# A change to a kernel

A Trainium2 kernel in Tile for eight cores. Each change is traced through the code before it is run; then its result is given, and at the end why.

## The inputs

From the reference program:

~~~python
kernel_name = 'mk_seq_postln_d1_jaxref_r4_711e97'
~~~

The reference program's inputs, by name, type and shape, before any split over the cores:

~~~text
L0_attn_x: bfloat16 [2, 2048, 256]
L0_attn_Wq: bfloat16 [256, 512]
L0_attn_Wk: bfloat16 [256, 512]
L0_attn_Wv: bfloat16 [256, 256]
L0_attn_Wo: bfloat16 [256, 256]
L0_attn_lambda_q1: bfloat16 [16]
L0_attn_lambda_k1: bfloat16 [16]
L0_attn_lambda_q2: bfloat16 [16]
L0_attn_lambda_k2: bfloat16 [16]
L0_attn_gamma: bfloat16 [256]
L0_attn_beta: bfloat16 [256]
L0_ffn_rn_g: bfloat16 [256]
L0_ffn_rn_b: bfloat16 [256]
L0_ffn_router_w: bfloat16 [8, 256]
L0_ffn_router_b: bfloat16 [8]
L0_ffn_ln_g: bfloat16 [8, 256]
L0_ffn_ln_b: bfloat16 [8, 256]
L0_ffn_w1: bfloat16 [8, 256, 1024]
L0_ffn_b1: bfloat16 [8, 1024]
L0_ffn_w2: bfloat16 [8, 1024, 256]
L0_ffn_b2: bfloat16 [8, 256]
~~~

## The kernel

This version passes the check below.

~~~python
import math
import numpy as np
import concourse.bass as bass
import concourse.tile as tile
from concourse import mybir
F32 = mybir.dt.float32
BF = mybir.dt.bfloat16
I32 = mybir.dt.int32
U32 = mybir.dt.uint32
ALU = mybir.AluOpType
ACT = mybir.ActivationFunctionType
AX = mybir.AxisListType
PSUM = bass.MemoryType.PSUM
N_CORES = 8
B, S, D, H, E, I = 2, 2048, 256, 16, 8, 1024
HD = 16
QN = 512
NB = 4
KT = 16
CH = 3
EPS = 1e-5
LAMBDA_INIT = 0.8 - 0.6 * math.exp(-0.3 * 11)
def input_shard_spec():
    return {"L0_attn_x": ("core_a", None, None)}
def kernel(tc: tile.TileContext, ins: dict, outs: list) -> None:
    nc = tc.nc
    x = ins["L0_attn_x"]
    out = outs[0]
    g = {k.replace("L0_attn_", "").replace("L0_ffn_", ""): v for k, v in ins.items()}
    mask_np = np.zeros((128, 2), np.float32)
    for p in range(128):
        mask_np[p, (p // 16) % 2] = 1.0
    mask_d = nc.inline_tensor(mask_np, name="mask_c")
    sel_np = np.zeros((E, E, 128), np.float32)
    for e in range(E):
        sel_np[e, e, :] = 1.0 / 256.0
    sel_d = nc.inline_tensor(sel_np, name="sel_c")
    ind_np = np.zeros((128, 8), np.float32)
    for p in range(128):
        ind_np[p, p // 16] = 1.0
    ind_d = nc.inline_tensor(ind_np, name="ind_c")
    iota_d = nc.inline_tensor(np.tile(np.arange(8, dtype=np.float32), (128, 1)), name="iota_c")
    from contextlib import ExitStack
    with ExitStack() as st:
        cp = st.enter_context(tc.tile_pool(name="const", bufs=1))
        wp = st.enter_context(tc.tile_pool(name="work", bufs=2))
        pp = st.enter_context(tc.tile_pool(name="probs", bufs=4))
        psb = st.enter_context(tc.tile_pool(name="psb", bufs=1, space=PSUM))
        psa = st.enter_context(tc.tile_pool(name="psa", bufs=1, space=PSUM))
        psm = st.enter_context(tc.tile_pool(name="psm", bufs=1, space=PSUM))
        early = ExitStack()
        ep = early.enter_context(tc.tile_pool(name="early", bufs=1))
        ew = early.enter_context(tc.tile_pool(name="earlyw", bufs=4))
        sp = early.enter_context(tc.tile_pool(name="slowp", bufs=2))
        bigc = [0]
        BANK = 2048
        def big(nm):
            o = bigc[0] % 2 * CH
            bigc[0] += 1
            return psb.tile([128, CH * 512], F32, name=nm, tag=f"big{o}", offset=o * BANK)
        def small(nm, nb):
            o = bigc[0] % 2 * CH
            if nb == 1:
                o += 2
            return psb.tile([128, nb * 512], F32, name=nm, tag=f"sm{o}", offset=o * BANK)
        def misc(shape, dt=F32, nm="misc"):
            return psm.tile(shape, dt, name=nm, tag="misc")
        def load_w(nm, cols, eng, pool):
            t = pool.tile([128, 2, cols], BF, name="w_" + nm)
            eng.dma_start(out=t[:], in_=g[nm][:, :].rearrange("(k p) c -> p k c", p=128))
            return t
        wk = load_w("Wk", 512, nc.scalar, ep)
        mask = cp.tile([128, 2], F32, name="mask")
        nc.scalar.dma_start(out=mask[:], in_=mask_d[:, :])
        wz = cp.tile([128, 512], BF, name="wz")
        nc.vector.memset(wz[:], 0.5)
        pid = nc.sync.partition_id()
        xg = []
        for j in range(4):
            t = ep.tile([128, 4, D], BF, name=f"xg{j}")
            off = ((pid + j) % 4) * 512
            nc.sync.dma_start(out=t[:], in_=x[0, bass.ds(off, 512), :].rearrange("(t p) d -> p t d", p=128))
            xg.append(t)
            if j == 0:
                wq = load_w("Wq", 512, nc.sync, ep)
                wv = load_w("Wv", 256, nc.sync, ep)
        identf = cp.tile([128, 128], F32, name="identf")
        nc.gpsimd.memset(identf[:], 0.0)
        nc.gpsimd.affine_select(out=identf[:], in_=identf[:], pattern=[[-1, 128]], compare_op=ALU.not_equal, fill=1.0, base=0, channel_multiplier=1)
        ident = cp.tile([128, 128], BF, name="ident")
        nc.vector.tensor_copy(out=ident[:], in_=identf[:])
        V = [cp.tile([128, 4, H, 32], BF, name=f"v{j}") for j in range(4)]
        for j in range(4):
            nc.gpsimd.memset(V[j][:], 0.0)
            nc.gpsimd.memset(V[j][:, :, :, HD:HD + 1], 1.0)
        ones = cp.tile([128, 128], BF, name="ones")
        nc.gpsimd.memset(ones[:], 1.0)
        nhalf = cp.tile([128, 2], F32, name="nhalf")
        nc.gpsimd.memset(nhalf[:], -0.5)
        econ = cp.tile([128, 1], F32, name="econ")
        nc.gpsimd.memset(econ[:], math.e)
        lam_in = cp.tile([128, 4, HD], BF, name="lam_in")
        for i, nm in enumerate(["lambda_q1", "lambda_k1", "lambda_q2", "lambda_k2"]):
            nc.sync.dma_start(out=lam_in[:, i, :], in_=g[nm][None, :].broadcast_to([128, HD]))
        ind = cp.tile([128, 8], BF, name="ind")
        nc.gpsimd.dma_start(out=ind[:], in_=ind_d[:, :])
        bet = cp.tile([128, D], BF, name="bet")
        nc.sync.dma_start(out=bet[:], in_=g["beta"][None, :].broadcast_to([128, D]))
        prm = cp.tile([32, D], BF, name="prm")
        nc.gpsimd.memset(prm[:], 0.0)
        nc.sync.dma_start(out=prm[0:8, :], in_=g["ln_g"][:, :])
        nc.sync.dma_start(out=prm[8:16, :], in_=g["ln_b"][:, :])
        nc.sync.dma_start(out=prm[16:24, :], in_=g["router_w"][:, :])
        nc.sync.dma_start(out=prm[24:25, :], in_=g["rn_g"][None, :])
        nc.sync.dma_start(out=prm[25:26, :], in_=g["rn_b"][None, :])
        gam = cp.tile([128, D], BF, name="gam")
        nc.sync.dma_start(out=gam[:], in_=g["gamma"][None, :].broadcast_to([128, D]))
        rb = cp.tile([128, E], BF, name="rb")
        nc.sync.dma_start(out=rb[:], in_=g["router_b"][None, :].broadcast_to([128, E]))
        wo = load_w("Wo", 256, nc.sync, cp)
        iota = cp.tile([128, 8], F32, name="iota")
        nc.sync.dma_start(out=iota[:], in_=iota_d[:, :])
        b1 = cp.tile([E, I], BF, name="b1")
        nc.sync.dma_start(out=b1[:], in_=g["b1"][:, :])
        sel = cp.tile([E, E, 128], BF, name="sel")
        nc.gpsimd.dma_start(out=sel[:], in_=sel_d[:, :, :])
        b2 = cp.tile([E, D], BF, name="b2")
        nc.sync.dma_start(out=b2[:], in_=g["b2"][:, :])
        w1 = []
        w2 = []
        for e in range(E):
            t = cp.tile([128, 2, I], BF, name=f"w1_{e}")
            nc.sync.dma_start(out=t[:], in_=g["w1"][e].rearrange("(k p) c -> p k c", p=128))
            w1.append(t)
        for e in range(E):
            t = cp.tile([128, 8, D], BF, name=f"w2_{e}")
            nc.sync.dma_start(out=t[:], in_=g["w2"][e].rearrange("(i p) d -> p i d", p=128))
            w2.append(t)
        xT = [ep.tile([128, 2, 512], BF, name=f"xT{j}") for j in range(4)]
        xb = cp.tile([128, NB, D], F32, name="xb")
        KTt = [[cp.tile([128, 512], BF, name=f"kt{m}_{j}") for j in range(4)] for m in range(4)]
        QZ = [cp.tile([128, 2, QN], BF, name=f"qz{m}") for m in range(4)]
        def transpose_x(j, split=False):
            ps = misc([128, 2, 512], BF, "xt_ps")
            for t in range(4):
                for k in range(2):
                    nc.tensor.transpose(ps[:, k, t * 128:(t + 1) * 128], xg[j][:, t, k * 128:(k + 1) * 128], ident[:])
            nc.vector.tensor_copy(out=xT[j][:], in_=ps[:])
        def q_mm(ps, m, c0, c1):
            for k in range(2):
                nc.tensor.matmul(ps, lhsT=wq[:, k, m * 128:(m + 1) * 128], rhs=xT[0][:, k, c0:c1], start=(k == 0), stop=(k == 1))
        def q_proj(m, c0, c1, ps):
            q_mm(ps, m, c0, c1)
            for s in range(2):
                nc.vector.tensor_scalar(out=QZ[m][:, s, c0:c1], in0=ps, scalar1=mask[:, s:s + 1], scalar2=None, op0=ALU.mult)
        def k_proj(ps, m, j, eng=None):
            for k in range(2):
                nc.tensor.matmul(ps, lhsT=wk[:, k, m * 128:(m + 1) * 128], rhs=xT[j][:, k, :], start=(k == 0), stop=(k == 1))
            if eng is None:
                nc.vector.tensor_copy(out=KTt[m][j][:], in_=ps)
            else:
                nc.scalar.copy(out=KTt[m][j][:], in_=ps)
        def v_proj(ps, j, h, act=False):
            for t in range(2):
                for k in range(2):
                    nc.tensor.matmul(ps[:, t * 256:(t + 1) * 256], lhsT=xT[j][:, k, (2 * h + t) * 128:(2 * h + t + 1) * 128], rhs=wv[:, k, :],
                                     start=(k == 0 and t == 0), stop=(k == 1), skip_group_check=True)
            dst = V[j][:, 2 * h:2 * h + 2, :, 0:HD]
            src = ps.rearrange("p (t h d) -> p t h d", t=2, h=H)
            if act:
                nc.scalar.copy(out=dst, in_=src)
            else:
                nc.vector.tensor_copy(out=dst, in_=src)
        ET = mybir.EngineType
        st.enter_context(tc.manual_schedule(engines={ET.PE, ET.Activation, ET.DVE}))
        def warm(ps, n):
            for _ in range(n):
                nc.tensor.matmul(ps, lhsT=wz[:, 0:128], rhs=wz[:], start=True, stop=True, skip_group_check=True)
        wps = psa.tile([128, 512], F32, name="acc")
        warm(wps[:], 9)
        transpose_x(0)
        k_proj(big("k0_ps")[:, 0:512], 0, 0, eng="act")
        q_proj(0, 0, 128, wps[:, 0:128])
        def startup_piece(ci, ps):
            if ci == 0:
                v_proj(ps, 0, 0)
                transpose_x(1)
            elif ci == 1:
                v_proj(ps, 0, 1)
            elif ci == 2:
                k_proj(ps, 0, 1)
                transpose_x(2)
            elif ci == 3:
                v_proj(ps, 1, 0)
            elif ci == 4:
                v_proj(ps, 1, 1)
            elif ci == 5:
                k_proj(ps, 0, 2)
                transpose_x(3)
            elif ci == 6:
                v_proj(ps, 2, 0)
            elif ci == 7:
                v_proj(ps, 2, 1)
            elif ci == 8:
                k_proj(ps, 0, 3)
            elif ci == 9:
                v_proj(ps, 3, 0)
            elif ci == 10:
                v_proj(ps, 3, 1)
            elif ci == 11:
                q_proj(0, 128, 512, ps[:, 0:384])
            elif ci == 12:
                q_proj(1, 0, 512, ps)
        nlam = cp.tile([128, 1], F32, name="nlam")
        def lam_fn():
            prod = wp.tile([128, 2, HD], F32, name="lprod")
            lsum = wp.tile([128, 2], F32, name="lsum")
            lv = lam_in[:].rearrange("p (a b) d -> p a b d", a=2)
            nc.vector.tensor_tensor(out=prod[:], in0=lv[:, :, 0, :], in1=lv[:, :, 1, :], op=ALU.mult)
            nc.vector.tensor_reduce(out=lsum[:], in_=prod[:], axis=AX.X, op=ALU.add)
            nc.scalar.activation(out=lsum[:], in_=lsum[:], func=ACT.Exp)
            nc.vector.tensor_tensor(out=nlam[:], in0=lsum[:, 1:2], in1=lsum[:, 0:1], op=ALU.subtract)
            nc.vector.tensor_scalar(out=nlam[:], in0=nlam[:], scalar1=-LAMBDA_INIT, scalar2=None, op0=ALU.add)
        prmT = cp.tile([128, 2, 32], F32, name="prmT")
        dgb = cp.tile([128, 2, E], F32, name="dgb")
        rwT = cp.tile([128, 2, E], F32, name="rwT")
        rbias = cp.tile([128, E], F32, name="rbias")
        hold = {}
        def prep_params():
            ps = misc([128, 2, 32], BF, "prm_ps")
            for k in range(2):
                nc.tensor.transpose(ps[:, k, :], prm[:, k * 128:(k + 1) * 128], ident[0:32, 0:32])
            nc.vector.tensor_copy(out=prmT[:], in_=ps[:])
            nc.vector.tensor_tensor(out=dgb[:], in0=prmT[:, :, 8:16], in1=prmT[:, :, 0:8], op=ALU.subtract)
            nc.vector.tensor_scalar(out=dgb[:], in0=dgb[:], scalar1=1.0 / 256.0, scalar2=None, op0=ALU.mult)
            for k in range(2):
                nc.vector.tensor_scalar(out=rwT[:, k, :], in0=prmT[:, k, 16:24], scalar1=prmT[:, k, 24:25], scalar2=None, op0=ALU.mult)
            for k in range(2):
                bb = wp.tile([128, 128], F32, name="rnb_b")
                nc.vector.tensor_scalar(out=bb[:], in0=ones[:], scalar1=prmT[:, k, 25:26], scalar2=None, op0=ALU.mult)
                hold["rnb", k] = bb
        def prep_params2():
            ps = misc([128, E], F32, "rb_ps")
            for k in range(2):
                nc.tensor.matmul(ps[:], lhsT=hold["rnb", k][:], rhs=prmT[:, k, 16:24], start=(k == 0), stop=(k == 1))
            nc.vector.tensor_tensor(out=rbias[:], in0=ps[:], in1=rb[:], op=ALU.add)
            for b in range(NB):
                nc.gpsimd.tensor_tensor(out=xb[:, b, :], in0=xg[0][:, b, :], in1=bet[:], op=ALU.add)
        def prep_w1a(e):
            for k in range(2):
                bb = wp.tile([128, 128], BF, name=f"dgb_b{k}")
                nc.vector.tensor_scalar(out=bb[:], in0=ones[:], scalar1=dgb[:, k, e:e + 1], scalar2=None, op0=ALU.mult)
                hold["dgb", e, k] = bb
        def prep_w1(e, h):
            ps = misc([128, 512], F32, "beta_ps")
            for k in range(2):
                bb = hold["dgb", e, k]
                nc.tensor.matmul(ps[:], lhsT=bb[:], rhs=w1[e][:, k, h * 512:(h + 1) * 512], start=(k == 0), stop=False)
            nc.tensor.matmul(ps[:], lhsT=sel[:, e, :], rhs=b1[:, h * 512:(h + 1) * 512], start=False, stop=True)
            for k in range(2):
                sl = w1[e][:, k, h * 512:(h + 1) * 512]
                nc.vector.scalar_tensor_tensor(out=sl, in0=sl, scalar=prmT[:, k, e:e + 1], in1=ps[:], op0=ALU.mult, op1=ALU.add)
        def rsqrt(v, n):
            y = wp.tile([128, n], F32, name=f"rs_o{n}")
            nc.gpsimd.tensor_tensor(out=y[:], in0=v, in1=nhalf[:, 0:n], op=ALU.pow)
            return y[:]
        def stats(src):
            s6 = wp.tile([128, 6], F32, name="bn6")
            mv = wp.tile([128, 2], F32, name="bn2")
            nc.vector.bn_stats(out=s6[:], in_=src)
            nc.vector.bn_aggr(out=mv[:], in_=s6[:])
            return mv
        asb = [cp.tile([128, D], BF, name=f"asb{b}") for b in range(NB)]
        def fin_a(b, m, acc):
            asv = wp.tile([128, 256], F32, name="asv")
            nc.vector.tensor_copy(out=asv[:], in_=acc[:, 0:256])
            hold["asv", b, m] = asv
        def fin_b(b, m):
            asv = hold.pop(("asv", b, m))
            ps = misc([128, 2, 128], F32, "den_ps")
            for s in range(2):
                nc.tensor.transpose(ps[:, s, :], asv[:, s * 128:(s + 1) * 128], identf[:])
            av4 = ps[:].rearrange("p s (h d) -> p s h d", d=32)
            rec = wp.tile([128, 2, 4], F32, name="rec")
            nc.vector.reciprocal(out=rec[:], in_=av4[:, :, :, HD])
            nc.vector.tensor_scalar(out=rec[:, 1, :], in0=rec[:, 1, :], scalar1=nlam[:, 0:1], scalar2=None, op0=ALU.mult)
            tmp = wp.tile([128, 2, 4, HD], F32, name="atmp")
            nc.vector.tensor_tensor(out=tmp[:], in0=av4[:, :, :, 0:HD], in1=rec[:].unsqueeze(3).broadcast_to([128, 2, 4, HD]), op=ALU.mult)
            nc.vector.tensor_tensor(out=asb[b][:, m * 64:(m + 1) * 64].rearrange("p (a d) -> p a d", a=4), in0=tmp[:, 0], in1=tmp[:, 1], op=ALU.add)
            if b > 0:
                nc.vector.copy_predicated(out=asb[b][:, m * 64:(m + 1) * 64], mask=flag[:].broadcast_to([128, 64]), data=aslow[b][:, m * 64:(m + 1) * 64])
        GROUPS = [(0, 1), (2,), (3,)]
        GOF = {0: (0, 0), 1: (0, 1), 2: (1, 0), 3: (2, 0)}
        xnT = [cp.tile([128, 2, 128 * len(gr)], BF, name=f"xnT{i}") for i, gr in enumerate(GROUPS)]
        comb = [cp.tile([128, E], F32, name=f"comb{b}") for b in range(NB)]
        yac = [cp.tile([128, D], F32, name=f"yac{b}") for b in range(NB)]
        yout = [cp.tile([128, D], BF, name=f"yout{b}") for b in range(NB)]
        aslow = [cp.tile([128, D], BF, name=f"aslow{b}") for b in range(NB)]
        for b in range(NB):
            nc.gpsimd.memset(aslow[b][:], 0.0)
        red = cp.tile([8, 4, 8], F32, name="red")
        flag = cp.tile([128, 1], I32, name="flag")
        LIM = (4.0 * 60.0) ** 2
        def g_sq(m, j):
            srcs = [KTt[m][j][:]] if j < 4 else [QZ[m][:, s, :] for s in range(2)]
            for i, src in enumerate(srcs):
                sq = ew.tile([128, 512], BF, name="ksq")
                nc.gpsimd.tensor_tensor(out=sq[:], in0=src, in1=src, op=ALU.mult)
                hold["sq", m, j, i] = sq
        def g_sq2(m, j):
            ps = misc([8, 512], F32, "sq_ps")
            n = 1 if j < 4 else 2
            for i in range(n):
                nc.tensor.matmul(ps[:], lhsT=ind[:], rhs=hold["sq", m, j, i][:], start=(i == 0), stop=(i == n - 1))
            nc.vector.tensor_reduce(out=red[:, m, j:j + 1], in_=ps[:], axis=AX.X, op=ALU.max)
        def g_flag():
            bd = wp.tile([8, 4], F32, name="g_bd")
            nc.vector.tensor_reduce(out=bd[:], in_=red[:, :, 0:4], axis=AX.X, op=ALU.max)
            nc.vector.tensor_tensor(out=bd[:], in0=bd[:], in1=red[:, :, 4], op=ALU.mult)
            nc.vector.tensor_scalar(out=bd[:], in0=bd[:], scalar1=LIM, scalar2=None, op0=ALU.is_le)
            ok = wp.tile([8, 1], F32, name="g_ok")
            nc.vector.tensor_reduce(out=ok[:], in_=bd[:], axis=AX.X, op=ALU.min)
            nc.vector.tensor_scalar(out=ok[:], in0=ok[:], scalar1=-1.0, scalar2=1.0, op0=ALU.mult, op1=ALU.add)
            un = wp.tile([8, 128], BF, name="g_un")
            nc.vector.tensor_scalar(out=un[:], in0=ones[0:8, :], scalar1=ok[:, 0:1], scalar2=None, op0=ALU.mult)
            ps = misc([128, 1], F32, "fl_ps")
            nc.tensor.matmul(ps[:], lhsT=un[:], rhs=ones[0:8, 0:1], start=True, stop=True)
            nc.vector.tensor_copy(out=flag[:], in_=ps[:])
        def slow_head(ps, pt, b, m, hh, s, t0):
            rows = slice(32 * hh, 32 * hh + 32)
            h = m * 4 + hh
            qs = QZ[m][rows, s, b * 128:(b + 1) * 128]
            mx = sp.tile([128, 4], F32, name="sl_mx")
            for j in range(4):
                nc.tensor.matmul(ps[:, 0:512], lhsT=qs, rhs=KTt[m][j][rows, :], start=True, stop=True)
                nc.vector.tensor_reduce(out=mx[:, j:j + 1], in_=ps[:, 0:512], axis=AX.X, op=ALU.max)
            nm = sp.tile([128, 1], F32, name="sl_nm")
            nc.vector.tensor_reduce(out=nm[:], in_=mx[:], axis=AX.X, op=ALU.max)
            nc.vector.tensor_scalar(out=nm[:], in0=nm[:], scalar1=-0.25, scalar2=None, op0=ALU.mult)
            o = ps[:, 1024:1024 + 32]
            for j in range(4):
                nc.tensor.matmul(ps[:, 0:512], lhsT=qs, rhs=KTt[m][j][rows, :], start=True, stop=True)
                p = sp.tile([128, 512], BF, name="sl_p")
                nc.scalar.activation(out=p[:], in_=ps[:, 0:512], func=ACT.Exp, scale=0.25, bias=nm[:, 0:1])
                for t in range(4):
                    nc.tensor.transpose(pt[:, t * 128:(t + 1) * 128], p[:, t * 128:(t + 1) * 128], ident[:])
                pT = sp.tile([128, 512], BF, name="sl_pT")
                nc.vector.tensor_copy(out=pT[:], in_=pt[:])
                for t in range(4):
                    nc.tensor.matmul(o, lhsT=pT[:, t * 128:(t + 1) * 128], rhs=V[j][:, t, h, :], start=(j == 0 and t == 0), stop=(j == 3 and t == 3))
            r = sp.tile([128, 1], F32, name="sl_r")
            nc.vector.reciprocal(out=r[:], in_=ps[:, 1024 + HD:1024 + HD + 1])
            if s == 0:
                nc.vector.tensor_scalar(out=t0[:], in0=ps[:, 1024:1024 + HD], scalar1=r[:, 0:1], scalar2=None, op0=ALU.mult)
            else:
                nc.vector.tensor_scalar(out=r[:], in0=r[:], scalar1=nlam[:, 0:1], scalar2=None, op0=ALU.mult)
                nc.vector.scalar_tensor_tensor(out=aslow[b][:, h * HD:(h + 1) * HD], in0=ps[:, 1024:1024 + HD], scalar=r[:, 0:1], in1=t0[:],
                                               op0=ALU.mult, op1=ALU.add)
        def g_if():
            fv = nc.values_load(flag[0:1, 0:1], engines=[ET.PE, ET.Activation, ET.DVE])
            ps = big("sl_ps")
            pt = misc([128, 512], BF, "sl_pt")
            with tc.If(fv > 0):
                for b in range(NB):
                    for m in range(4):
                        for hh in range(4):
                            t0 = sp.tile([128, HD], F32, name="sl_t0")
                            for s in range(2):
                                slow_head(ps, pt, b, m, hh, s, t0)
        T = {}
        def p0(b):
            if b == 0:
                nc.vector.copy_predicated(out=asb[b][:], mask=flag[:].broadcast_to([128, D]), data=aslow[b][:])
            ps = misc([128, 2, 128], BF, "at_ps")
            for k in range(2):
                nc.tensor.transpose(ps[:, k, :], asb[b][:, k * 128:(k + 1) * 128], ident[:])
            aT = wp.tile([128, 2, 128], BF, name="aT")
            nc.vector.tensor_copy(out=aT[:], in_=ps[:])
            T[b] = [aT]
        def p1(b):
            aT, = T[b]
            ps = misc([128, D], F32, "wo_ps")
            for k in range(2):
                nc.tensor.matmul(ps[:], lhsT=aT[:, k, :], rhs=wo[:, k, :], start=(k == 0), stop=(k == 1))
            mv = stats(ps[:])
            ve = wp.tile([128, 1], F32, name="ve")
            nc.vector.tensor_scalar(out=ve[:], in0=mv[:, 1:2], scalar1=EPS, scalar2=None, op0=ALU.add)
            r = rsqrt(ve[:], 1)
            t = wp.tile([128, D], F32, name="ln_t")
            nc.vector.scalar_tensor_tensor(out=t[:], in0=ps[:], scalar=mv[:, 0:1], in1=gam[:], op0=ALU.subtract, op1=ALU.mult)
            y = wp.tile([128, D], F32, name="ln_y")
            nc.vector.scalar_tensor_tensor(out=y[:], in0=t[:], scalar=r, in1=xb[:, b, :], op0=ALU.mult, op1=ALU.add)
            mv = stats(y[:])
            vv = wp.tile([128, 2], F32, name="vv")
            nc.vector.tensor_scalar(out=vv[:, 0:1], in0=mv[:, 1:2], scalar1=1.0 + EPS, scalar2=EPS * EPS, op0=ALU.mult, op1=ALU.add)
            nc.vector.tensor_scalar(out=vv[:, 1:2], in0=mv[:, 1:2], scalar1=EPS, scalar2=None, op0=ALU.add)
            r = rsqrt(vv[:], 2)
            xn = wp.tile([128, D], F32, name="xn")
            nc.vector.tensor_scalar(out=xn[:], in0=y[:], scalar1=mv[:, 0:1], scalar2=r[:, 0:1], op0=ALU.subtract, op1=ALU.mult)
            hid = wp.tile([128, D], F32, name="hid")
            nc.gpsimd.tensor_scalar(out=hid[:], in0=y[:], scalar1=mv[:, 0:1], scalar2=r[:, 1:2], op0=ALU.subtract, op1=ALU.mult)
            T[b] = [xn, hid]
        def p2(b):
            xn, hid = T[b]
            gi, go = GOF[b]
            ps = misc([128, 2, 128], F32, "xn_ps")
            for k in range(2):
                nc.tensor.transpose(ps[:, k, :], xn[:, k * 128:(k + 1) * 128], identf[:])
            nc.vector.tensor_scalar(out=xnT[gi][:, :, go * 128:(go + 1) * 128], in0=ps[:], scalar1=1.0, scalar2=None, op0=ALU.add)
            xnf = wp.tile([128, 2, 128], F32, name="xnf")
            nc.vector.tensor_copy(out=xnf[:], in_=ps[:])
            T[b] = [xnf, hid]
        def p3(b):
            xnf, hid = T[b]
            ps = misc([128, E], F32, "lg_ps")
            for k in range(2):
                nc.tensor.matmul(ps[:], lhsT=xnf[:, k, :], rhs=rwT[:, k, :], start=(k == 0), stop=(k == 1))
            lg = wp.tile([128, E], F32, name="lg")
            nc.vector.tensor_tensor(out=lg[:], in0=ps[:], in1=rbias[:], op=ALU.add)
            mx = wp.tile([128, 8], F32, name="mx")
            nc.vector.max(out=mx[:], in_=lg[:])
            ww = wp.tile([128, 2], F32, name="ww")
            nc.vector.tensor_tensor(out=ww[:, 1:2], in0=mx[:, 1:2], in1=mx[:, 0:1], op=ALU.subtract)
            nc.gpsimd.tensor_tensor(out=ww[:, 1:2], in0=econ[:], in1=ww[:, 1:2], op=ALU.pow)
            ix = wp.tile([128, 8], U32, name="ix")
            nc.vector.max_index(out=ix[:], in_max=mx[:], in_values=lg[:])
            ixf = wp.tile([128, 8], F32, name="ixf")
            nc.vector.tensor_copy(out=ixf[:], in_=ix[:])
            T[b] = [hid, ww, ixf]
        def p4(b):
            hid, ww, ixf = T[b]
            nc.vector.tensor_scalar(out=ww[:, 0:1], in0=ww[:, 1:2], scalar1=1.0, scalar2=None, op0=ALU.add)
            nc.vector.reciprocal(out=ww[:, 0:1], in_=ww[:, 0:1])
            nc.vector.tensor_tensor(out=ww[:, 1:2], in0=ww[:, 1:2], in1=ww[:, 0:1], op=ALU.mult)
            c2 = wp.tile([128, 8], F32, name="c2")
            nc.vector.tensor_scalar(out=comb[b][:], in0=iota[:], scalar1=ixf[:, 0:1], scalar2=ww[:, 0:1], op0=ALU.is_equal, op1=ALU.mult)
            nc.vector.tensor_scalar(out=c2[:], in0=iota[:], scalar1=ixf[:, 1:2], scalar2=ww[:, 1:2], op0=ALU.is_equal, op1=ALU.mult)
            nc.vector.tensor_tensor(out=comb[b][:], in0=comb[b][:], in1=c2[:], op=ALU.add)
            cb = wp.tile([128, E], BF, name="cb")
            nc.vector.tensor_copy(out=cb[:], in_=comb[b][:])
            T[b] = [hid, cb]
        def p5(b):
            hid, cb = T[b]
            ps = misc([E, 128], BF, "ct_ps")
            nc.tensor.transpose(ps[:], cb[:], ident[:])
            cT = wp.tile([E, 128], BF, name="cT")
            nc.vector.tensor_copy(out=cT[:], in_=ps[:])
            T[b] = [hid, cT]
        def p6(b):
            hid, cT = T[b]
            ps = misc([128, D], F32, "b2_ps")
            nc.tensor.matmul(ps[:], lhsT=cT[:], rhs=b2[:], start=True, stop=True)
            nc.vector.tensor_tensor(out=yac[b][:], in0=ps[:], in1=hid[:], op=ALU.add)
        POST = [(p0, 0), (p1, 0), (p2, 4), (p3, 5), (p4, 6), (p5, 7), (p6, 7)]
        hg = {}
        def g1(gi, c0):
            w = 128 * len(GROUPS[gi])
            per = CH * 512 // w
            pb = 512 // w
            c1 = min(64, c0 + per)
            if gi == 0 and c0 == 0:
                early.close()
                hg["pool"] = st.enter_context(tc.tile_pool(name="hgp", bufs=1))
                hg[0] = hg["pool"].tile([128, 64, 256], BF, name="hG", tag="hG")
            if gi == 1 and c0 == 0:
                hg[1] = hg[2] = hg["pool"].tile([128, 64, 256], BF, name="hG2", tag="hG")
            G = hg[gi][:, :, 0:256] if gi == 0 else hg[gi][:].rearrange("p c (u t) -> p (c u) t", u=2)[:, (gi - 1) * 64:gi * 64, :]
            ps = big("g1_ps")
            for c in range(c0, c1):
                e, i = divmod(c, 8)
                for k in range(2):
                    nc.tensor.matmul(ps[:, (c - c0) * w:(c - c0 + 1) * w], lhsT=w1[e][:, k, i * 128:(i + 1) * 128],
                                     rhs=xnT[gi][:, k, :], start=(k == 0 and (c - c0) % pb == 0), stop=(k == 1), skip_group_check=True)
            nc.scalar.activation(out=G[:, c0:c1, :].rearrange("p c t -> p (c t)"), in_=ps[:, 0:(c1 - c0) * w], func=ACT.Gelu)
            return c1
        def g1_all(gi):
            c = 0
            while c < 64:
                c = g1(gi, c)
        g2ps = {}
        def g2(b, e, half, alt=False):
            gi, go = GOF[b]
            G = hg[gi]
            if half == 0:
                g2ps[b, e] = psa.tile([128, 512], F32, name="acc")[:, 0:D] if alt else misc([128, D], F32, "g2_ps")[:]
            ps = g2ps[b, e]
            for i in range(4 * half, 4 * half + 4):
                c = e * 8 + i
                lh = G[:, c, go * 128:(go + 1) * 128] if gi == 0 else G[:].rearrange("p c (u t) -> p (c u) t", u=2)[:, (gi - 1) * 64 + c, :]
                nc.tensor.matmul(ps, lhsT=lh, rhs=w2[e][:, i, :], start=(i == 0), stop=(i == 7))
            if half == 1:
                nc.vector.scalar_tensor_tensor(out=yac[b][:], in0=ps, scalar=comb[b][:, e:e + 1], in1=yac[b][:], op0=ALU.mult, op1=ALU.add)
        from concourse.kernels.custom_comms.mesh import tile_mesh_allgather_device
        of = out[:, :, :].rearrange("n s d -> (n s) d").rearrange("(r b p) d -> p r b d", p=128, b=NB)
        def final(b):
            mv = stats(yac[b][:])
            ve = wp.tile([128, 1], F32, name="ve2")
            nc.vector.tensor_scalar(out=ve[:], in0=mv[:, 1:2], scalar1=EPS, scalar2=None, op0=ALU.add)
            r = rsqrt(ve[:], 1)
            nc.vector.tensor_scalar(out=yout[b][:], in0=yac[b][:], scalar1=mv[:, 0:1], scalar2=r, op0=ALU.subtract, op1=ALU.mult)
            ev = cp.tile([128, N_CORES, D], BF, name="every", tag="every")
            tile_mesh_allgather_device(tc, ev[:], yout[b][:], "R p f -> S p R f", replica_groups=[list(range(N_CORES))])
            nc.sync.dma_start(out=of[:, :, b, :], in_=ev[:])
        banks = [(b, m, kp, hh) for b in range(NB) for m in range(4) for kp in range(KT // 2) for hh in range(4)]
        NST = 32
        chunks = [banks[i:i + 2] for i in range(0, NST, 2)] + [banks[i:i + CH] for i in range(NST, len(banks), CH)]
        accs = {}
        def qk(ci):
            st2 = ci * 2 < NST
            ps = small("s_ps", 2) if st2 else big("s_ps")
            pc = None
            if st2:
                pc = small("pc_ps", 1)
                bigc[0] += 1
            for r in range(2):
                for j, (b, m, kp, hh) in enumerate(chunks[ci]):
                    kt = 2 * kp + r
                    rows = slice(32 * hh, 32 * hh + 32)
                    nc.tensor.matmul(ps[:, j * 512 + r * 256:j * 512 + r * 256 + 256],
                                     lhsT=KTt[m][kt // 4][rows, (kt % 4) * 128:(kt % 4 + 1) * 128],
                                     rhs=QZ[m][rows, :, b * 128:(b + 1) * 128], start=True, stop=True, skip_group_check=True)
            if st2:
                startup_piece(ci, pc[:])
            return ps
        def exp(ci, ps):
            n = len(chunks[ci]) * 512
            p = pp.tile([128, CH * 512], BF, name="p_sb")
            nc.scalar.activation(out=p[:, 0:n], in_=ps[:, 0:n], func=ACT.Exp, scale=0.25)
            return p
        def av(ci, p):
            segs = []
            for j, (b, m, kp, hh) in enumerate(chunks[ci]):
                if not segs or segs[-1][0][1:3] != (b, m):
                    segs.append([])
                segs[-1].append((j, b, m, kp, hh))
            for seg in segs:
                av_seg(ci, p, seg)
        def av_seg(ci, p, seg):
            for r in range(2):
                for j, b, m, kp, hh in seg:
                    if (b, m) not in accs:
                        accs[(b, m)] = psa.tile([128, 512], F32, name="acc")
                    kt = 2 * kp + r
                    o = j * 512 + r * 256
                    nc.tensor.matmul(accs[(b, m)][32 * hh:32 * hh + 32, 0:256], lhsT=V[kt // 4][:, kt % 4, m * 4 + hh, :],
                                     rhs=p[:, o:o + 256], start=(kt == 0), stop=(kt == KT - 1), skip_group_check=True)
            for j, b, m, kp, hh in seg:
                if kp == KT // 2 - 1 and hh == 3:
                    fin_a(b, m, accs[(b, m)])
                    at(ci + 2, fin_b, b, m)
        work = {}
        def at(ci, fn, *a):
            work.setdefault(ci, []).append((fn, a))
        def k_late(m, j):
            k_proj(misc([128, 512], F32, "k_ps")[:], m, j)
        def q_late(m):
            q_proj(m, 0, 512, misc([128, 512], F32, "q_ps")[:])
        n0 = NST // 2
        used = set()
        def cof(bank):
            return bank // 2 if bank < NST else n0 + (bank - NST) // CH
        def job(t, *fns):
            while t in used:
                t += 1
            used.add(t)
            for f in fns:
                at(t, *f)
            return t
        for b in range(NB):
            for m in range(4):
                used.add(cof(b * 128 + m * 32 + 31) + 2)
        at(12, lam_fn)
        t = 8
        for m in range(1, 4):
            if m > 1:
                t = job(t + 1, (q_late, m))
            for j in range(4):
                t = job(t + 1, (k_late, m, j))
        t = job(t + 1, (prep_params,))
        t = job(t + 1, (prep_params2,))
        for i in range(20):
            t = job(t + 1, (g_sq2, i // 5, i % 5))
            at(t - 3, g_sq, i // 5, i % 5)
        t = job(t + 2, (g_flag,))
        at(t + 2, g_if)
        def post(b, t):
            t = job(t, (p0, b))
            t = job(t + 1, (p1, b))
            t = job(t + 4, (p2, b))
            t2 = job(t + 1, (p3, b))
            at(t2 + 1, p4, b)
            t3 = job(t2 + 2, (p5, b))
            t3 = job(t3 + 1, (p6, b))
            return t, t3
        fin = [cof(b * 128 + 127) + 3 for b in range(NB)]
        post(0, max(t + 3, fin[0]))
        tw = t + 3
        for e in range(E):
            at(tw, prep_w1a, e)
            for h in range(2):
                tw = job(tw + 1, (prep_w1, e, h))
        g1t, t = post(1, fin[1])
        g1t = max(g1t, tw) + 1
        pre = {g1t: [(g1_all, (0,))]}
        t = max(t, g1t) + 1
        for e in range(E):
            for bb in range(2):
                t = job(t, (g2, bb, e, 0), (g2, bb, e, 1)) + 2
        at(t, final, 0)
        at(t + 2, final, 1)
        post(2, fin[2])
        n = len(chunks)
        pend = []
        s_ps = qk(0)
        for ci in range(n):
            p = exp(ci, s_ps)
            pend.append((ci, p))
            if ci in pre:
                av(*pend.pop(0))
                for fn, a in pre[ci]:
                    fn(*a)
            if ci + 1 < n:
                s_ps = qk(ci + 1)
            if len(pend) > 1:
                av(*pend.pop(0))
            if ci in work:
                for fn, a in work.pop(ci):
                    fn(*a)
        L = NB - 1
        c = g1(1, 0)
        for pr in pend:
            av(*pr)
        c = g1(1, c)
        while work:
            for fn, a in work.pop(min(work)):
                fn(*a)
        p0(L)
        c = g1(1, c)
        p1(L)
        while c < 64:
            c = g1(1, c)
        g2(2, 0, 0, alt=True)
        g2(2, 0, 1)
        g2(2, 1, 0)
        g2(2, 1, 1)
        p2(L)
        c = g1(2, 0)
        p3(L)
        p4(L)
        c = g1(2, c)
        g2(2, 2, 0, alt=True)
        g2(2, 2, 1)
        p5(L)
        g2(2, 3, 0, alt=True)
        g2(2, 3, 1)
        p6(L)
        jobs = [(2, e) for e in range(4, E)] + [(L, e) for e in range(E)]
        i = 0
        while jobs or c < 64:
            if c < 64:
                c = g1(2, c)
            for _ in range(2):
                if jobs and (jobs[0][0] == 2 or jobs[0][1] * 8 + 8 <= c - 12 or c == 64):
                    b, e = jobs.pop(0)
                    g2(b, e, 0, alt=i % 2 == 1)
                    g2(b, e, 1)
                    i += 1
                    if (b, e) == (2, E - 1):
                        final(2)
        final(L)
~~~

## The check

Each version is built for the chip and then run in the instruction-level simulator with its race detector on. The run must end, and the outputs must be finite and agree with the reference within bounds. A version can fail by a data race, a semaphore race, a deadlock, NaN or inf, wrong values, a read of memory that it has not written, or a refusal by the build. The simulator fills memory that was never written with NaN and refuses most reads of bytes that still belong to an earlier tile. Tile gives a tile its slot at its first write; tiles of one tag take their slots in the order in which the code first writes them, while other ready work may be reordered; a deadlock over slots is found when the kernel is built. The race detector takes semaphore waits and drains, with what follows from them, as order. Queue order serves between TensorE's matmuls and transposes, except in the row-tile case below; on another engine it does not order a compute instruction's write after an earlier compute instruction's read, whatever the distance. It also counts as data races, when nothing orders them, two engines on one PSUM bank and 32-partition quadrant, reads included; two matmuls from different row tiles of one tiling mode into one bank and quadrant; and two Pool instructions in which different Q7 cores both read or both write the same 16 partitions, the cores being counted from each operand's start partition. A wait on an engine's compute instruction covers its earlier compute instructions. Most reads of SBUF or PSUM bytes last written under another tensor's name are refused, padding included.

## Change 1, to the kernel above

~~~diff
--- before.py
+++ after.py
@@ -46,13 +46,13 @@
         wp = st.enter_context(tc.tile_pool(name="work", bufs=2))
         pp = st.enter_context(tc.tile_pool(name="probs", bufs=4))
         psb = st.enter_context(tc.tile_pool(name="psb", bufs=1, space=PSUM))
-        psa = st.enter_context(tc.tile_pool(name="psa", bufs=1, space=PSUM))
-        psm = st.enter_context(tc.tile_pool(name="psm", bufs=1, space=PSUM))
+        psm = st.enter_context(tc.tile_pool(name="psm", bufs=2, space=PSUM))
         early = ExitStack()
         ep = early.enter_context(tc.tile_pool(name="early", bufs=1))
         ew = early.enter_context(tc.tile_pool(name="earlyw", bufs=4))
         sp = early.enter_context(tc.tile_pool(name="slowp", bufs=2))
         bigc = [0]
+        pcc = [0]
         BANK = 2048
         def big(nm):
             o = bigc[0] % 2 * CH
@@ -60,11 +60,17 @@
             return psb.tile([128, CH * 512], F32, name=nm, tag=f"big{o}", offset=o * BANK)
         def small(nm, nb):
             o = bigc[0] % 2 * CH
-            if nb == 1:
-                o += 2
+            bigc[0] += 1
             return psb.tile([128, nb * 512], F32, name=nm, tag=f"sm{o}", offset=o * BANK)
+        def piece():
+            pcc[0] += 1
+            if pcc[0] % 2 and pcc[0] < 27:
+                return psb.tile([128, 512], F32, name="pc", tag="pc2", offset=2 * BANK)[:]
+            return misc([128, 512], F32, "pcm")[:]
         def misc(shape, dt=F32, nm="misc"):
             return psm.tile(shape, dt, name=nm, tag="misc")
+        def acct():
+            return psm.tile([128, 512], F32, name="acc", tag="misc")
         def load_w(nm, cols, eng, pool):
             t = pool.tile([128, 2, cols], BF, name="w_" + nm)
             eng.dma_start(out=t[:], in_=g[nm][:, :].rearrange("(k p) c -> p k c", p=128))
@@ -176,41 +182,11 @@
         def warm(ps, n):
             for _ in range(n):
                 nc.tensor.matmul(ps, lhsT=wz[:, 0:128], rhs=wz[:], start=True, stop=True, skip_group_check=True)
-        wps = psa.tile([128, 512], F32, name="acc")
+        wps = acct()
         warm(wps[:], 9)
         transpose_x(0)
         k_proj(big("k0_ps")[:, 0:512], 0, 0, eng="act")
-        q_proj(0, 0, 128, wps[:, 0:128])
-        def startup_piece(ci, ps):
-            if ci == 0:
-                v_proj(ps, 0, 0)
-                transpose_x(1)
-            elif ci == 1:
-                v_proj(ps, 0, 1)
-            elif ci == 2:
-                k_proj(ps, 0, 1)
-                transpose_x(2)
-            elif ci == 3:
-                v_proj(ps, 1, 0)
-            elif ci == 4:
-                v_proj(ps, 1, 1)
-            elif ci == 5:
-                k_proj(ps, 0, 2)
-                transpose_x(3)
-            elif ci == 6:
-                v_proj(ps, 2, 0)
-            elif ci == 7:
-                v_proj(ps, 2, 1)
-            elif ci == 8:
-                k_proj(ps, 0, 3)
-            elif ci == 9:
-                v_proj(ps, 3, 0)
-            elif ci == 10:
-                v_proj(ps, 3, 1)
-            elif ci == 11:
-                q_proj(0, 128, 512, ps[:, 0:384])
-            elif ci == 12:
-                q_proj(1, 0, 512, ps)
+        q_proj(0, 0, 256, wps[:, 0:256])
         nlam = cp.tile([128, 1], F32, name="nlam")
         def lam_fn():
             prod = wp.tile([128, 2, HD], F32, name="lprod")
@@ -287,7 +263,7 @@
             tmp = wp.tile([128, 2, 4, HD], F32, name="atmp")
             nc.vector.tensor_tensor(out=tmp[:], in0=av4[:, :, :, 0:HD], in1=rec[:].unsqueeze(3).broadcast_to([128, 2, 4, HD]), op=ALU.mult)
             nc.vector.tensor_tensor(out=asb[b][:, m * 64:(m + 1) * 64].rearrange("p (a d) -> p a d", a=4), in0=tmp[:, 0], in1=tmp[:, 1], op=ALU.add)
-            if b > 0:
+            if b > 1:
                 nc.vector.copy_predicated(out=asb[b][:, m * 64:(m + 1) * 64], mask=flag[:].broadcast_to([128, 64]), data=aslow[b][:, m * 64:(m + 1) * 64])
         GROUPS = [(0, 1), (2,), (3,)]
         GOF = {0: (0, 0), 1: (0, 1), 2: (1, 0), 3: (2, 0)}
@@ -360,7 +336,7 @@
             fv = nc.values_load(flag[0:1, 0:1], engines=[ET.PE, ET.Activation, ET.DVE])
             ps = big("sl_ps")
             pt = misc([128, 512], BF, "sl_pt")
-            with tc.If(fv > 0):
+            with tc.If(fv > 0, preferred_fallthrough_block=False):
                 for b in range(NB):
                     for m in range(4):
                         for hh in range(4):
@@ -369,7 +345,7 @@
                                 slow_head(ps, pt, b, m, hh, s, t0)
         T = {}
         def p0(b):
-            if b == 0:
+            if b <= 1:
                 nc.vector.copy_predicated(out=asb[b][:], mask=flag[:].broadcast_to([128, D]), data=aslow[b][:])
             ps = misc([128, 2, 128], BF, "at_ps")
             for k in range(2):
@@ -482,7 +458,7 @@
             gi, go = GOF[b]
             G = hg[gi]
             if half == 0:
-                g2ps[b, e] = psa.tile([128, 512], F32, name="acc")[:, 0:D] if alt else misc([128, D], F32, "g2_ps")[:]
+                g2ps[b, e] = acct()[:, 0:D] if alt else misc([128, D], F32, "g2_ps")[:]
             ps = g2ps[b, e]
             for i in range(4 * half, 4 * half + 4):
                 c = e * 8 + i
@@ -501,17 +477,14 @@
             ev = cp.tile([128, N_CORES, D], BF, name="every", tag="every")
             tile_mesh_allgather_device(tc, ev[:], yout[b][:], "R p f -> S p R f", replica_groups=[list(range(N_CORES))])
             nc.sync.dma_start(out=of[:, :, b, :], in_=ev[:])
-        banks = [(b, m, kp, hh) for b in range(NB) for m in range(4) for kp in range(KT // 2) for hh in range(4)]
-        NST = 32
+        banks = [(b, 0, kp, hh) for kp in range(KT // 2) for b in range(2) for hh in range(4)]
+        banks += [(b, m, kp, hh) for b in range(NB) for m in range(4) if m > 0 or b > 1 for kp in range(KT // 2) for hh in range(4)]
+        NST = 68
         chunks = [banks[i:i + 2] for i in range(0, NST, 2)] + [banks[i:i + CH] for i in range(NST, len(banks), CH)]
         accs = {}
         def qk(ci):
             st2 = ci * 2 < NST
             ps = small("s_ps", 2) if st2 else big("s_ps")
-            pc = None
-            if st2:
-                pc = small("pc_ps", 1)
-                bigc[0] += 1
             for r in range(2):
                 for j, (b, m, kp, hh) in enumerate(chunks[ci]):
                     kt = 2 * kp + r
@@ -519,8 +492,6 @@
                     nc.tensor.matmul(ps[:, j * 512 + r * 256:j * 512 + r * 256 + 256],
                                      lhsT=KTt[m][kt // 4][rows, (kt % 4) * 128:(kt % 4 + 1) * 128],
                                      rhs=QZ[m][rows, :, b * 128:(b + 1) * 128], start=True, stop=True, skip_group_check=True)
-            if st2:
-                startup_piece(ci, pc[:])
             return ps
         def exp(ci, ps):
             n = len(chunks[ci]) * 512
@@ -539,7 +510,7 @@
             for r in range(2):
                 for j, b, m, kp, hh in seg:
                     if (b, m) not in accs:
-                        accs[(b, m)] = psa.tile([128, 512], F32, name="acc")
+                        accs[(b, m)] = psb.tile([128, 512], F32, name="accx", tag="accx", offset=5 * BANK) if (b, m) == (1, 0) else acct()
                     kt = 2 * kp + r
                     o = j * 512 + r * 256
                     nc.tensor.matmul(accs[(b, m)][32 * hh:32 * hh + 32, 0:256], lhsT=V[kt // 4][:, kt % 4, m * 4 + hh, :],
@@ -552,13 +523,19 @@
         def at(ci, fn, *a):
             work.setdefault(ci, []).append((fn, a))
         def k_late(m, j):
-            k_proj(misc([128, 512], F32, "k_ps")[:], m, j)
+            k_proj(piece(), m, j)
         def q_late(m):
-            q_proj(m, 0, 512, misc([128, 512], F32, "q_ps")[:])
+            q_proj(m, 0, 512, piece())
+        def q_rest():
+            q_proj(0, 256, 512, piece()[:, 0:256])
+        def v_late(j, h):
+            v_proj(piece(), j, h)
         n0 = NST // 2
         used = set()
         def cof(bank):
             return bank // 2 if bank < NST else n0 + (bank - NST) // CH
+        def lastc(b, m):
+            return cof(max(i for i, k in enumerate(banks) if k[:2] == (b, m)))
         def job(t, *fns):
             while t in used:
                 t += 1
@@ -568,14 +545,16 @@
             return t
         for b in range(NB):
             for m in range(4):
-                used.add(cof(b * 128 + m * 32 + 31) + 2)
-        at(12, lam_fn)
-        t = 8
-        for m in range(1, 4):
-            if m > 1:
-                t = job(t + 1, (q_late, m))
-            for j in range(4):
-                t = job(t + 1, (k_late, m, j))
+                used.add(lastc(b, m) + 1)
+                used.add(lastc(b, m) + 2)
+        plan = [(0, v_late, 0, 0), (1, transpose_x, 1), (2, v_late, 0, 1), (3, k_late, 0, 1), (4, q_late, 1), (5, transpose_x, 2),
+                (6, v_late, 1, 0), (7, k_late, 1, 0), (8, v_late, 1, 1), (9, k_late, 0, 2), (10, k_late, 1, 1), (11, transpose_x, 3),
+                (12, k_late, 1, 2), (13, v_late, 2, 0), (14, lam_fn), (15, v_late, 2, 1), (16, k_late, 0, 3), (17, k_late, 1, 3), (18, q_rest),
+                (19, v_late, 3, 0), (20, q_late, 2), (21, k_late, 2, 0), (22, v_late, 3, 1), (23, k_late, 2, 1), (24, k_late, 2, 2),
+                (25, k_late, 2, 3), (26, q_late, 3), (27, k_late, 3, 0), (28, k_late, 3, 1), (29, k_late, 3, 2), (30, k_late, 3, 3)]
+        for pl in plan:
+            at(pl[0], *pl[1:])
+        t = 33
         t = job(t + 1, (prep_params,))
         t = job(t + 1, (prep_params2,))
         for i in range(20):
@@ -592,7 +571,7 @@
             t3 = job(t2 + 2, (p5, b))
             t3 = job(t3 + 1, (p6, b))
             return t, t3
-        fin = [cof(b * 128 + 127) + 3 for b in range(NB)]
+        fin = [lastc(b, 3) + 3 for b in range(NB)]
         post(0, max(t + 3, fin[0]))
         tw = t + 3
         for e in range(E):
~~~

### Trace

**Step 1. The hunks.**
- Pools: `psa` goes (one bank) and `psm` gets `bufs=2`. Counter `pcc` is new.
- `small`: always at offset `o`, and it now advances `bigc` itself.
- `piece()`: tag `pc2` at bank 2 on odd counts below 27, otherwise a `misc` tile. `acct()`: an accumulator under tag `misc`.
- `wps` comes from `acct()`. `q_proj(0, 0, 256, ...)` replaces columns 0:128. `startup_piece` is removed.
- `fin_b` predicates for `b > 1` only; `p0` predicates whole rows for `b <= 1`.
- `tc.If` gets `preferred_fallthrough_block=False`.
- `g2`'s alternate tile comes from `acct()`.
- `banks`: b = 0 and 1 interleaved for m = 0, then the rest. `NST = 68`.
- `accs[(1, 0)]` is `accx` at bank 5; every other accumulator is `acct()`.
- A fixed `plan` replaces the startup pieces and the m = 1..3 jobs. `lastc` replaces index formulas, and two trips per (b, m) are reserved.

**Step 2. PSUM space.** `psb` spans banks 0..5: big0 = 0-2, big3 = 3-5, sm0 = 0-1, sm3 = 3-4, pc2 = 2, accx = 5. `psm` has two one-bank slots. The total is 8 banks, exactly PSUM. Every `misc` tile is at most 2048 bytes: `[128, 2, 512]` BF is 2048 and `[128, 512]` F32 is 2048.

**Step 3. Which bank does each chunk take?** `k0_ps` takes big0 and leaves `bigc` = 1. Chunk 0 takes sm3, chunk 1 sm0, and chunk 33 (`bigc` = 34) sm0. Chunk 34 takes big3 and chunk 35 big0. Between small chunks, a write to a slot follows the `exp` of two chunks before.

**Step 4. Does big3 hit a live `accx`?** The first 64 banks are kp-major with 8 per kp, so (1, 0) ends at index 63, chunk 31. The loop calls `av` of the previous chunk, so `av(31)` and its `fin_a` come at ci = 32. `qk(34)` is emitted at ci = 33. The last reader precedes the overlapping write in code order, so the release can be met. Nothing used bank 5 before `accx`'s first write at ci = 3.

**Step 5. Does `pc2` hit big0?** Counting pieces in `plan`: 8 v, 15 k, 3 q_late and 1 q_rest make 27. The 25th, the last odd one below 27, is `k_late(3, 0+1)` at ci = 28. The 27th goes to `misc`. big0 is written next by `qk(35)` at ci = 34. At the start, `k0_ps` is copied out by ScalarE before the first piece at ci = 0. sm0 uses banks 0-1 only, so DVE reads in bank 2 share no bank with PE writes there.

**Step 6. Can two `misc` slots deadlock?** `wps` holds one slot while `transpose_x(0)` uses the other; both end in DVE reads ahead of the loop. From ci = 1, acc (0, 0) holds one slot and short tiles cycle through the other. Each short tile is last read inside its own function, including both halves of `g2`, which sit in one job. acc (0, 0) ends at chunk 29 (`fin_a` at ci = 30); acc (0, 1) starts with chunk 32 at ci = 33. In later chunks that straddle two pairs, `fin_a` of the first segment is emitted before the second segment's first matmul. Slots come from free ones rather than by strict turn, and at most one long holder exists. `g_if` takes `pt` beside the live accumulator: two slots, two tiles. In the tail, the last `fin_a` precedes the first `g2(..., alt=True)`.

**Step 7. Are K and V ready for kp-major order?** `qk(4*kp)` is emitted at ci = 4kp-1. `KTt[0][1]` is needed at ci 7 and written at 3; j = 2 is needed at 15, written at 9; j = 3 is needed at 23, written at 16. `av` for kp starts at ci = 4kp+1, before that trip's work. V is needed at 1, 5, 9, 13, 17, 21, 25, 29 and written at 0, 2, 6, 8, 13, 15, 19, 22. Transposes at 1, 5 and 11 precede their users: 3 and 6; 9, 12 and 13; 16, 17 and 19. No read finds unwritten bytes.

**Step 8. Queries and later m.** Chunks 0..31 read QZ[0] for b = 0 and 1, columns 0:256, which `q_proj(0, 0, 256)` wrote. Columns 256:512 come at ci 18; `g_sq(0, 4)` and b = 2 read them later. `qk(32)` at ci 31 needs QZ[1] (ci 4) and KTt[1][0] (ci 7). (0, 2) starts at bank 96, chunk 34+28//3 = 43; KTt[2] is complete at 25. KTt[3] is complete at 30, before bank 128.

**Step 9. Accumulation flags.** acc (0, 0) and accx are separate banks, and within each, quadrant `hh` starts once at kt = 0. `v_proj` starts only at t = 0, k = 0; the t = 1 group meets clear bits and overwrites. In `qk`, each bank takes one row group per chunk; the next chunk in that bank is behind `exp`. No row-tile clash appears.

**Step 10. Flag and predication.** `prep_params` lands at 34, `prep_params2` at 35, g_sq2 from 36 (g_sq from 33, after all K). Reserved 44, 45, 54 and 55 put the last at 59, `g_flag` at 61 and `g_if` at 63. Would `fin_b(1, 0)` at 33 read an unwritten `flag`? The new condition `b > 1` avoids that. `p0(1)` applies the predicate to all 256 columns at fin[1] = 96+3 = 99. `p0(0)` is at 67, after `g_if`. b = 2 begins at chunk 96. `nlam`, at ci 14, precedes the first `fin_b` at 31.

**Step 11. Work buffers.** `ksq` has 4 slots. Before `g_sq2(i)` only the squares of i, i+1 and i+2 are outstanding, at most four tiles, since `g_sq(i+3)` is no earlier than t_i and is appended after it. `asv` lives one trip.

**Step 12. Early pool.** `p2(1)` comes at 104 and `prep_w1` ends before it, so `g1_all(0)` runs at about 105. The last `early` use is `g_if` at 63, so closing it there is safe. `post(2)` starts at 143 of 182 chunks and finishes before `g1(1, 0)`.

**Step 13. `preferred_fallthrough_block=False`.** The definition of `tc.If` is not printed and the Trainium skill does not say what it accepts. By its name it alters branch layout, not data. This remains an unseen line and carries no fault on its own.

**Step 14. Weighing.** The riskiest new access is `accx` in bank 5 under big3; `fin_a` at ci = 32 ahead of `qk(34)` at ci = 33 closes it. Next is the shared two-slot tag, closed by every other tile ending in its own function. No traced place leads to a failure, so a pass is forecast, with residual doubt over slot assignment and the keyword.

Verdict before the run: it passes the check (chance of passing: 82 in 100).

### Result

The version passed the check.

## Why change 1 passed

A near version deadlocked:

~~~text
concourse.bass_interp.DeadlockException: Deadlock detected!
Tile ksq_982 (needed by I-983, InstTensorTensor from kernel.py::284) is waiting for a slot of tag 'ksq' (without tag= or offset=, a tile's tag is its name) of pool 'earlyw' (bufs=4); all of that tag's slots are held by ksq_878, ksq_917, ksq_942, ksq_962.
Tile s_ps_849 (needed by I-850, InstMatmult from kernel.py::492) is waiting for a slot of tag 'big0' of pool 'psb' (bufs=1); live tiles on the bytes of that tag's free slots: accx_378.
If the tiles on a line above must be live at the same time, raise bufs= for their tag or give some of them another tag.
[cut]
~~~

From that version to this one:

~~~diff
--- before.py
+++ after.py
@@ -65,6 +65,6 @@
         def piece():
             pcc[0] += 1
-            if pcc[0] % 2 and pcc[0] < 40:
-                return psb.tile([128, 512], F32, name="pc", tag="pc5", offset=5 * BANK)[:]
+            if pcc[0] % 2 and pcc[0] < 27:
+                return psb.tile([128, 512], F32, name="pc", tag="pc2", offset=2 * BANK)[:]
             return misc([128, 512], F32, "pcm")[:]
         def misc(shape, dt=F32, nm="misc"):
@@ -264,5 +264,5 @@
             nc.vector.tensor_tensor(out=tmp[:], in0=av4[:, :, :, 0:HD], in1=rec[:].unsqueeze(3).broadcast_to([128, 2, 4, HD]), op=ALU.mult)
             nc.vector.tensor_tensor(out=asb[b][:, m * 64:(m + 1) * 64].rearrange("p (a d) -> p a d", a=4), in0=tmp[:, 0], in1=tmp[:, 1], op=ALU.add)
-            if b > 0:
+            if b > 1:
                 nc.vector.copy_predicated(out=asb[b][:, m * 64:(m + 1) * 64], mask=flag[:].broadcast_to([128, 64]), data=aslow[b][:, m * 64:(m + 1) * 64])
         GROUPS = [(0, 1), (2,), (3,)]
@@ -346,5 +346,5 @@
         T = {}
         def p0(b):
-            if b == 0:
+            if b <= 1:
                 nc.vector.copy_predicated(out=asb[b][:], mask=flag[:].broadcast_to([128, D]), data=aslow[b][:])
             ps = misc([128, 2, 128], BF, "at_ps")
@@ -480,5 +480,5 @@
         banks = [(b, 0, kp, hh) for kp in range(KT // 2) for b in range(2) for hh in range(4)]
         banks += [(b, m, kp, hh) for b in range(NB) for m in range(4) if m > 0 or b > 1 for kp in range(KT // 2) for hh in range(4)]
-        NST = 64
+        NST = 68
         chunks = [banks[i:i + 2] for i in range(0, NST, 2)] + [banks[i:i + CH] for i in range(NST, len(banks), CH)]
         accs = {}
@@ -511,5 +511,5 @@
                 for j, b, m, kp, hh in seg:
                     if (b, m) not in accs:
-                        accs[(b, m)] = psb.tile([128, 512], F32, name="accx", tag="accx", offset=2 * BANK) if (b, m) == (1, 0) else acct()
+                        accs[(b, m)] = psb.tile([128, 512], F32, name="accx", tag="accx", offset=5 * BANK) if (b, m) == (1, 0) else acct()
                     kt = 2 * kp + r
                     o = j * 512 + r * 256
~~~

The place most likely to break is `accx`, the accumulator of (1, 0), which lies inside a score buffer. It sits at `offset=5 * BANK`, in big3 (banks 3 to 5), while small chunks use at most banks 3 and 4 of it. (1, 0) ends at bank index 63, chunk 31, and its last matmuls and `fin_a` are issued at ci = 32.

`NST = 68` keeps chunks 0 to 33 small. Chunk 34 is the first big one and takes big3. Its `qk` is issued at ci = 33, after `fin_a`, so the bytes can be released.

In the near version `NST = 64` made chunks 32 and 33 big, and `accx` was at bank 2. Chunk 32 took big3 and chunk 33 took big0, banks 0 to 2. At ci = 32 the loop issues `qk(ci + 1)` before `av(31)`. The score matmul needed bank 2, while the accumulator's last matmuls, which `fin_a` waits for, stood behind it in the fixed PE order.

The message fits this: `s_ps_849` waits for a slot of `big0`, on whose bytes `accx_378` is still live. The `ksq` line is likely a consequence, since the matmuls that free those tiles are also PE work. Moving `accx` to bank 5 with `NST = 64` would meet chunk 32 at ci = 31, so the longer small phase decides (not run). The rule comes from the message and from the code's order: a tile's last use must not be queued behind an instruction that needs its bytes.

On a chip. No chip run of this version is shown, and a pass in the simulator leaves that open.

The trace in hindsight. The forecast was right. Step 4 decided it, with step 3's count: chunk 34 takes big3 at ci = 33, while `fin_a` of (1, 0) comes at ci = 32. Recounted: 27 pieces, the 25th at ci = 28; `g_sq2` jobs at 36 to 43, 46 to 53 and 56 to 59; `g_flag` at 61, `g_if` at 63; `g1_all(0)` at 105; 182 chunks. Step 13 rested on the unprinted definition of `tc.If`, and step 6 partly on how Tile chooses a free slot. The pass settles both for the build and the simulator. Step 11's limit of four live `ksq` tiles also holds, so the near version's `ksq` line does not point to a shortage here.

To carry over. When an accumulator is overlaid on a rotating score buffer by `offset=`, find the first chunk after the accumulator's first write whose tile covers its bank and check that the accumulator's last use does not wait behind this chunk's matmul. Count the loop's lookahead, here `qk(ci + 1)` before the delayed `av`.
